# A change to a kernel

A Trainium2 kernel in raw Bass. Each change is traced through the code before it is run; then its result is given, and at the end why.

## The inputs

From the reference program:

~~~python
kernel_name = 'mk_prb_d1_jaxref_r4_e641d0'
_drawn_inputs = setup_inputs
def setup_inputs(seed: int=0):
    np.random.seed(seed)
    _w = jnp.asarray
    def _L0_attn_setup():
        import jax, jax.numpy as jnp
        import numpy as np
        B, S, H, NH = (1, 1024, 256, 16)
        DH = H // NH
        def _split_heads(x):
            b, s, h = x.shape
            return jnp.transpose(x.reshape(b, s, NH, DH), (0, 2, 1, 3))
        key = jax.random.key(seed)
        ks = jax.random.split(key, 9)
        sc = 0.02
        return {'queries': jax.random.normal(ks[0], (B, S, H), jnp.float32), 'keys': jax.random.normal(ks[1], (B, S, H), jnp.float32), 'values': jax.random.normal(ks[2], (B, S, H), jnp.float32), 'Wq_w': jax.random.normal(ks[3], (H, H), jnp.float32) * sc, 'Wq_b': jax.random.normal(ks[4], (H,), jnp.float32) * sc, 'Wk_w': jax.random.normal(ks[5], (H, H), jnp.float32) * sc, 'Wk_b': jax.random.normal(ks[6], (H,), jnp.float32) * sc, 'Wv_w': jax.random.normal(ks[7], (H, H), jnp.float32) * sc, 'Wv_b': jax.random.normal(ks[8], (H,), jnp.float32) * sc}
    _L0_attn_in = _L0_attn_setup()
    def _L0_ffn_setup():
        import jax, jax.numpy as jnp
        import numpy as np
        MAX_VAL = 100.0
        key = jax.random.key(seed)
        k1, k2, k3 = jax.random.split(key, 3)
        B, S, D_IN, D_OUT = (4, 2048, 256, 256)
        x = jax.random.normal(k1, (B, S, D_IN), dtype=jnp.float32)
        weights = jax.random.normal(k2, (D_OUT, D_IN), dtype=jnp.float32)
        scale = jnp.ones((D_OUT,), dtype=jnp.float32)
        bias = jax.random.normal(k3, (D_OUT,), dtype=jnp.float32)
        return {'x': x, 'weights': weights, 'scale': scale, 'bias': bias}
    _L0_ffn_in = _L0_ffn_setup()
    _d = {'L0_attn_queries': _L0_attn_in['queries'], 'L0_attn_keys': _L0_attn_in['keys'], 'L0_attn_values': _L0_attn_in['values'], 'L0_attn_Wq_w': _L0_attn_in['Wq_w'], 'L0_attn_Wq_b': _L0_attn_in['Wq_b'], 'L0_attn_Wk_w': _L0_attn_in['Wk_w'], 'L0_attn_Wk_b': _L0_attn_in['Wk_b'], 'L0_attn_Wv_w': _L0_attn_in['Wv_w'], 'L0_attn_Wv_b': _L0_attn_in['Wv_b'], 'L0_ffn_weights': _L0_ffn_in['weights'], 'L0_ffn_scale': _L0_ffn_in['scale'], 'L0_ffn_bias': _L0_ffn_in['bias']}
    _x0 = _d['L0_attn_queries']
    _d['L0_attn_queries'] = jax.random.normal(jax.random.fold_in(jax.random.key(seed), 1), (16, 1024, 256), dtype=_x0.dtype)
    del _x0
    return _d
def setup_inputs(seed=0):
    import zlib
    import numpy as np
    out = dict(_drawn_inputs(seed))
    spreads = {'L0_ffn_scale': (1.0, 0.2)}
    factors = {'L0_attn_keys': 8.0,
     'L0_attn_values': 8.0,
     'L0_attn_Wq_w': 8.0,
     'L0_attn_Wq_b': 8.0,
     'L0_attn_Wk_w': 8.0,
     'L0_attn_Wk_b': 55.889,
     'L0_attn_Wv_w': 8.0,
     'L0_attn_Wv_b': 64.0}
    for name, (base, spread) in spreads.items():
        noise = np.random.default_rng([zlib.crc32(name.encode()), seed]).standard_normal(out[name].shape)
        drawn = base * np.exp(spread * noise) if base else spread * noise
        out[name] = jnp.asarray(drawn.astype(out[name].dtype))
    for name, factor in factors.items():
        out[name] = (out[name] * factor).astype(out[name].dtype)
    return out
~~~

## The kernel

This version passes the check below. Parts that the changes do not touch are left out, as marked.

~~~python
from contextlib import ExitStack
import concourse.bass as bass
from concourse import mybir
FP32 = mybir.dt.float32
BF16 = mybir.dt.bfloat16
FP32R = mybir.dt.float32r
ALU = mybir.AluOpType
ACT = mybir.ActivationFunctionType
AX = mybir.AxisListType
def attention_block(nc: bass.Bass, x, keys_t, values_t, wq_t, bq, wk_t, bk, wv_t, bv, wf_t, scale, bias, out):
    P = 128
    NB, S, H = x.shape
    T = keys_t.shape[1]
    NH = 16
    DH = H // NH
    EPS = 1e-5
    LIMIT = 100.0
    BANK = 512
    IC = H // P
    HALF = NH // 2
    GROUP = 4
    J = H * 4 // S * 4
    NST = S // P
    NTH = T // BANK
    NTC = T // P
    NA = S // BANK
    TERMS = (0, 0, 1)
    KTERMS = (0, 1, 0)
    KS = len(TERMS) * DH
    MROWS = 3
    KM = KS + MROWS
    SIDES = 2
    SIDE = P // SIDES
    PAIRS = HALF // SIDES
# ... lines 35 to 40 stand in the diff
    with ctx:
        def sb(name, shape, dt):
            return ctx.enter_context(nc.sbuf_tensor(name, shape, dt))
        def sem(name):
            return ctx.enter_context(nc.semaphore(name))
        recip_dram = nc.dram_tensor("recip", (HALF, S), FP32, kind="Internal").ap()
        kstack = sb("kstack", [P, NH // SIDES, T], FP32R)
        qstack = [sb(f"qstack{i}", [P, PAIRS, S], FP32R) for i in range(2)]
        kstack_f = kstack[:, :, :].bitcast(FP32)
        qstack_f = [q[:, :, :].bitcast(FP32) for q in qstack]
        vones = sb("vones", [P, NTC, NH, DH, 2], FP32)
        probs = sb("probs", [P, 2 * GROUP, 2 * BANK], FP32)
# ... lines 53 to 62 stand in the diff
        taken = sb("taken", [P, 2, BANK], FP32)
        fin = sb("fin", [P, 2, S], FP32)
        wq_sb = sb("wq_sb", [P, IC, H], FP32)
        wf_sb = sb("wf_sb", [P, IC, H], FP32)
        bias_parts = sb("bias_parts", [3, H], BF16)
        bias_ones = sb("bias_ones", [3, P], BF16)
        sums = sb("sums", [HALF * S // P, P], FP32)
        ident = sb("ident", [P, P], FP32)
# ... lines 71 to 77 left out
        rstd = sb("rstd", [P, NA, J], FP32)
        shift = sb("shift", [P, NA, J], FP32)
# ... lines 80 to 99 left out
        score_ps = [ctx.enter_context(nc.psum_tensor(f"score_ps{i}", [P, 2 * BANK], FP32)) for i in range(2)]
        value_ps = ctx.enter_context(nc.psum_tensor("value_ps", [P, BANK], FP32))
        RING = 3
        ring = [ctx.enter_context(nc.psum_tensor(f"ring{i}", [P, BANK], FP32)) for i in range(RING)]
# ... lines 104 to 112 left out
        s_ks = sem("s_ks")
# ... lines 114 to 122 left out
        s_stats = sem("s_stats")
        s_mv = sem("s_mv")
        s_rc = sem("s_rc")
        s_rstd = sem("s_rstd")
        s_xn = sem("s_xn")
        s_xT = sem("s_xT")
        s_xTc = sem("s_xTc")
        s_q = sem("s_q")
        s_qr = sem("s_qr")
        s_qc = sem("s_qc")
        s_split = sem("s_split")
# ... lines 134 to 139 stand in the diff
        s_mm = sem("s_mm")
        s_mx = sem("s_mx")
        s_mc = sem("s_mc")
        s_ms = sem("s_ms")
        s_mT = sem("s_mT")
        s_mrow = sem("s_mrow")
        s_rows = [sem(f"s_rows{i}") for i in range(2)]
        s_scores = sem("s_scores")
        s_probs = sem("s_probs")
# ... lines 149 to 158 left out
        def wait(eng, s, value):
            if not (isinstance(value, int) and value <= 0):
                eng.wait_ge(s, value)
        def quad_of(q):
            return q // (NA * NTC // 2), q // (NTC // 2) % NA, q % (NTC // 2)
        def unit_of(u):
            g, a, tp = quad_of(u // GROUP)
# ... lines 166 to 220 stand in the diff
            def load_x(b):
                sp.dma_start(xin[:, :, :, :], x[b].rearrange("(a p j) c -> p a j c", p=P, j=J)).then_inc(s_xin, 16)
            def stack_keys(oc):
                for side in range(SIDES):
                    for r, term in enumerate(KTERMS):
                        row = side * SIDE + r * DH
                        sp.dma_start(kstack_f[row:row + DH, oc * PAIRS:(oc + 1) * PAIRS, :],
                                     key_parts[term][side * SIDE:(side + 1) * SIDE, oc, :]).then_inc(s_kd, 16)
            def fixed(value):
                return value if isinstance(value, int) else sp.to_reg(value)
# ... lines 231 to 235 left out
            def spread_reciprocals(b, hh):
# ... lines 237 to 239 left out
                sp.dma_start(fin[:, 1, :], recip_dram.unsqueeze(1).broadcast_to([HALF, DH, S])).then_inc(s_spread, 16)
            def load_queries(b, hh, g):
                for side in range(SIDES):
                    for pair in (2 * g, 2 * g + 1):
                        for r, term in enumerate(TERMS):
                            row = side * SIDE + r * DH
                            sp.dma_start(qstack_f[hh][row:row + DH, pair, :],
                                         parts[side * SIDE + pair:(side + 1) * SIDE:PAIRS, term, hh, :]
                                         ).then_inc(s_load[hh][g], 16)
            def gather(b, hh, a):
                before, now = fixed((b * 2 + hh) * 16), fixed(b * 8 + hh * 4 + a + 1)
                if a == 0:
                    wait(sp, s_out, before)
                sp.wait_ge(s_taken, now)
                g = a // NA
                for side in range(SIDES):
                    row = side * SIDE + g * 2 * DH
                    sp.dma_start(fin[row:row + 2 * DH, :, (a % NA) * BANK:(a % NA + 1) * BANK],
                                 taken[side * SIDE:(side + 1) * SIDE, a % 2, :]).then_inc(s_gather[a % 2], 16)
# ... lines 259 to 265 left out
            sp.dma_start(wq_sb[:, :, :], wq_t.rearrange("(c p) o -> p c o", p=P)).then_inc(s_wq, 16)
# ... lines 267 to 272 left out
            sp.wait_ge(s_ks, NA)
            sp.wait_ge(s_ones, 3)
            for oc in range(2):
                stack_keys(oc)
# ... lines 277 to 290 stand in the diff
                    spread_reciprocals(*last)
                    fb, fh = last
# ... lines 293 to 341 stand in the diff
                    pe.wait_ge(s_probs, b * 2 * UNITS + hh * UNITS + GROUP * (q + 1))
                    if tp == 0:
                        wait(pe, s_taken, b * 8 + hh * 4 + q // 4)
                for h4 in range(GROUP):
                    side, j = h4 // 2, h4 % 2
                    mm = pe.matmul(value_ps[h4 * 32:(h4 + 1) * 32, :],
                                   vones[:, 2 * tp + c, hh * HALF + side * PAIRS + 2 * g + j, :, :],
                                   probs[:, q % 2 * GROUP + c * 2 + j, side * BANK:(side + 1) * BANK],
                                   start=(tp == 0 and c == 0), stop=(tp == NTC // 2 - 1 and c == 1))
                if c == 1:
                    mm.then_inc(s_pv, 1)
            def maxima(b, hh, n, to):
                where = place(b, hh, n)
                if where is None:
                    assert to == len(users) % RING
                    users.append(users[-RING])
                    return
                nb, nh, side, pair, st, th = where
                if n % (TILES // 2) == 0:
                    pe.wait_ge(s_load[nh][pair // 2], nb * LOADS + LOADS)
                rows = slice(side * SIDE, side * SIDE + KS)
                ps = bank(b, to, s_mx, 2 * TILES, hh * TILES + n + 1)
                pe.matmul(ps[:, :], qstack[nh][rows, pair, st * P:(st + 1) * P],
                          kstack[rows, nh * PAIRS + pair, th * BANK:(th + 1) * BANK],
                          start=True, stop=True).then_inc(s_mm, 1)
            def turn_maxima(b, hh, to):
                ps = bank(b, to, s_mrow, 2, hh + 1)
                pe.wait_ge(s_ms, b * 2 + hh + 1)
                rows = ps[0:MROWS * HALF, :].bitcast(BF16)
                for st in range(NST):
                    mm = pe.transpose(rows[:, st * P:(st + 1) * P], mparts[:, st, :, :, :], identb[:, :])
# ... lines 373 to 398 stand in the diff
            for n, (a, oc, to) in enumerate(KEY_JOBS):
                ps = bank(-1, to, s_kr, 0, n + 1)
                for ic in range(IC):
                    mm = pe.matmul(ps[:, :], wk_sb[:, ic, oc * P:(oc + 1) * P],
                                   keys_sb[:, ic, a * BANK:(a + 1) * BANK],
                                   start=(ic == 0), stop=(ic == IC - 1))
                mm.then_inc(s_kp, 1)
            pe.wait_ge(s_id, 6)
            pe.wait_ge(s_wf, 48)
# ... lines 408 to 419 stand in the diff
                for i in range(2):
                    tc = 2 * n + i
                    dst = ps[:, i * H:(i + 1) * H]
                    pe.matmul(dst, ones_row, bv_row, start=True, stop=False)
                    for ic in range(IC):
                        mm = pe.matmul(dst, vals_sb[:, ic, tc * P:(tc + 1) * P], wv_sb[:, ic, :],
                                       start=False, stop=(ic == IC - 1))
                mm.then_inc(s_vp, 1)
# ... lines 428 to 518 stand in the diff
            def reduce_bank(b, hh, n, src):
                where = place(b, hh, n)
                if where is None:
                    return
                side, pair, st, th = where[2:]
                h = side * PAIRS + pair
                dve.wait_ge(s_mm, b * 2 * TILES + hh * TILES + n + 1)
                nc.vector.tensor_reduce(mx[:, st, h, th:th + 1], ring[src][:, :], AX.X, ALU.max).then_inc(s_mx, 1)
            def split_maxima(b, hh):
                step = b * 8 + hh * 4
                dve.wait_ge(s_mx, b * 2 * TILES + (hh + 1) * TILES)
                nc.vector.tensor_reduce(mneg[:, :, :], mx[:, :, :, :], AX.X, ALU.max, negate=True).then_inc(s_mc, 1)
                whole, rest = (m[:, :, :].rearrange("p t (s i) -> p t s i", s=SIDES) for m in (mneg, mrest))
                term = [mparts[:, :, :, k, :] for k in range(MROWS)]
                wait(dve, s_mT, b * 2 + hh)
                dve.wait_ge(s_mc, step + 1)
                nc.vector.tensor_copy(term[0], whole).then_inc(s_mc, 1)
                dve.wait_ge(s_mc, step + 2)
                nc.vector.tensor_tensor(rest, whole, term[0], ALU.subtract).then_inc(s_mc, 1)
                dve.wait_ge(s_mc, step + 3)
                nc.vector.tensor_copy(term[1], rest).then_inc(s_mc, 1)
                dve.wait_ge(s_mc, step + 4)
                nc.vector.tensor_tensor(term[2], rest, term[1], ALU.subtract).then_inc(s_ms, 1)
            def statistics(b, a, j):
                if (a, j) == (0, 0):
                    dve.wait_ge(s_xin, (b + 1) * 16 + 16)
# ... lines 545 to 565 stand in the diff
            def split_keys(a):
                high, low = (part[:, :, a * BANK:(a + 1) * BANK] for part in key_parts_r)
                dve.wait_ge(s_kr, 2 * a + 2)
                nc.vector.tensor_copy(high, key_proj[a]).then_inc(s_kc, 1)
                dve.wait_ge(s_kc, a + 1)
                nc.vector.tensor_tensor(low, key_proj[a], key_parts[0][:, :, a * BANK:(a + 1) * BANK],
                                        ALU.subtract).then_inc(s_ks, 1)
            nc.vector.memset(bias_ones[:, :], 1.0).then_inc(s_ones, 1)
            nc.vector.memset(kstack_f[:, 0:PAIRS, :], 1.0).then_inc(s_ones, 1)
            ROW_TILES = [(a, j) for a in range(NA) for j in range(J)]
            for a, j in ROW_TILES:
                statistics(-1, a, j)
            dve.wait_ge(s_stats, len(ROW_TILES))
# ... lines 579 to 581 left out
            nc.vector.tensor_scalar(sign_sb, wft_sb, 0.0, 2.0, ALU.is_ge, ALU.mult).then_inc(s_sg, 1)
# ... lines 583 to 587 left out
            nc.vector.tensor_copy(parts_bf[1], bias_row).then_inc(s_bs, 1)
            dve.wait_ge(s_bs, 3)
            nc.vector.tensor_tensor(parts_bf[2], bias_row, parts_bf[1], ALU.subtract).then_inc(s_bs, 1)
# ... lines 591 to 598 stand in the diff
                ins = nc.vector.tensor_tensor(wf_sb[:, ic, :], scale_ps, sign_sb[:, ic, :], ALU.mult)
            ins.then_inc(s_ws, 1)
# ... lines 601 to 633 stand in the diff
            def tt(dst, in0, in1, op):
                return nc.gpsimd.tensor_tensor(dst, in0, in1, op)
            ones_block = C_ONE.broadcast_to([P, 2 * BANK]).rearrange("p (o s) -> p o s", o=2)
            def root(b, a):
                step = (b + 1) * 16 + a * 8
                small = [c.broadcast_to([P, J]) for c in (C_EPS, C_MHALF, C_3HALF, C_MONE)]
# ... lines 640 to 642 left out
                tt(varp[:, :], meanvar[:, a, :, 1], eps, ALU.add).then_inc(s_rc, 1)
                pool.wait_ge(s_rc, step + 1)
                tt(r, varp[:, :], mhalf, ALU.pow).then_inc(s_rc, 1)
                pool.wait_ge(s_rc, step + 2)
                tt(newton[:, :], r, r, ALU.mult).then_inc(s_rc, 1)
                pool.wait_ge(s_rc, step + 3)
                tt(newton[:, :], newton[:, :], varp[:, :], ALU.mult).then_inc(s_rc, 1)
                pool.wait_ge(s_rc, step + 4)
                tt(newton[:, :], newton[:, :], mhalf, ALU.mult).then_inc(s_rc, 1)
                pool.wait_ge(s_rc, step + 5)
                tt(newton[:, :], newton[:, :], threehalf, ALU.add).then_inc(s_rc, 1)
                pool.wait_ge(s_rc, step + 6)
                tt(r, r, newton[:, :], ALU.mult).then_inc(s_rc, 1)
                pool.wait_ge(s_rc, step + 7)
# ... lines 657 to 662 stand in the diff
                        for g in range(2):
                            wait(pool, s_load[hh][g], (b + 1) * LOADS)
                cols = slice(a * BANK, (a + 1) * BANK)
                pool.wait_ge(s_qr, (b + 1) * 4 + a * 2 + 2)
                tt(parts_r[:, 0, :, cols], proj[:, :, :], ones_block, ALU.mult).then_inc(s_qc, 1)
                pool.wait_ge(s_qc, (b + 1) * 2 + a + 1)
                tt(parts_r[:, 1, :, cols], proj[:, :, :], parts[:, 0, :, cols], ALU.subtract).then_inc(s_split, 1)
            def base(b):
# ... lines 671 to 683 stand in the diff
                pool.wait_ge(s_spread, (b * 2 + hh + 1) * 16)
                tt(fin[:, 0, :], fin[:, 0, :], fin[:, 1, :], ALU.mult).then_inc(s_norm, 1)
                pool.wait_ge(s_norm, b * 2 + hh + 1)
                pool.wait_ge(s_bcopy, b * 16 + 16)
                tt(fin[:, 1, :].rearrange("p (a q j) -> p a q j", a=NA, j=J),
                   base_cur[:, hh, :].rearrange("p (a q j) -> p a q j", a=NA, j=J),
                   fin[:, 0, :].rearrange("p (a j q) -> p a q j", a=NA, j=J), ALU.add).then_inc(s_res, 1)
            nc.gpsimd.memset(kstack_f[:, PAIRS:, :], 1.0).then_inc(s_ones, 1)
            for i, value in enumerate((EPS, -0.5, 1.5, -1.0, 1.0)):
                ins = nc.gpsimd.memset(const[:, i:i + 1], value)
            ins.then_inc(s_id, 1)
            nc.gpsimd.memset(ident[:, :], 0.0).then_inc(s_id, 1)
# ... lines 696 to 698 left out
            for m in (ident, identb):
                nc.gpsimd.affine_select(out=m[:, :], in_=m[:, :], compare_op=ALU.not_equal, fill=1.0, base=0,
                                        pattern=[[-1, P]], channel_multiplier=1).then_inc(s_id, 1)
# ... lines 702 to 717 stand in the diff
def kernel(**inputs):
    import numpy as np
    import concourse.bacc as bacc
# ... lines 721 to 744 left out
~~~

## The check

Each version is built for the chip and then run in the instruction-level simulator with its race detector on. The run must end, and the outputs must be finite and agree with the reference within bounds. A version can fail by a data race, a semaphore race, a deadlock, NaN or inf, wrong values, a read of memory that it has not written, or a refusal by the build. The simulator fills memory that was never written with NaN and refuses most reads of bytes that still belong to an earlier tile. The race detector takes semaphore waits and drains, with what follows from them, as order. Queue order serves between TensorE's matmuls and transposes, except in the row-tile case below; on another engine it does not order a compute instruction's write after an earlier compute instruction's read, whatever the distance. It also counts as data races, when nothing orders them, two engines on one PSUM bank and 32-partition quadrant, reads included; two matmuls from different row tiles of one tiling mode into one bank and quadrant; and two Pool instructions in which different Q7 cores both read or both write the same 16 partitions, the cores being counted from each operand's start partition. A wait on an engine's compute instruction covers its earlier compute instructions. Most reads of SBUF or PSUM bytes last written under another tensor's name are refused, padding included.

## Change 1, to the kernel above

~~~diff
--- before.py
+++ after.py
@@ -35,6 +35,7 @@
     LOADS = SIDES * 2 * len(TERMS) * 16
     QUADS = HALF // GROUP * NA * (NTC // 2)
     UNITS = QUADS * GROUP
+    DUOS = UNITS // 2
     TILES = HALF * NST * NTH
     EXP_SCALE = float(DH) ** -0.5
     ctx = ExitStack()
@@ -53,10 +54,10 @@
         parts = sb("parts", [P, 2, 2, S], FP32)
         parts_r = parts[:, :, :, :].bitcast(FP32R)
         proj = sb("proj", [P, 2, BANK], FP32)
-        mrows = proj[0:MROWS * HALF, :, :].rearrange("p o s -> p (o s)")
+        mrows = sb("mrows", [MROWS * HALF, S], FP32)
         xin = sb("xin", [P, NA, J, H], FP32)
         xn = sb("xn", [P, NA, J, H], FP32)
-        xnT = sb("xnT", [P, IC, BANK], FP32)
+        xnT = sb("xnT", [P, NA, IC, BANK], FP32)
         dense = sb("dense", [P, NA, 2, BANK], FP32)
         base_new = sb("base_new", [P, NA, J * H], FP32)
         base_cur = sb("base_cur", [P, NA, J * H], FP32)
@@ -134,6 +135,8 @@
         s_load = [[sem(f"s_load{i}{g}") for g in range(2)] for i in range(2)]
         s_f = sem("s_f")
         s_dense = sem("s_dense")
+        s_clip = sem("s_clip")
+        s_nrm = sem("s_nrm")
         s_base = sem("s_base")
         s_badd = sem("s_badd")
         s_bcopy = sem("s_bcopy")
@@ -166,55 +169,42 @@
             return 2 * g + u % 2, a, 2 * tp + u % GROUP // 2
         def ring_order(jobs, first):
             return [(*job, (first + n) % RING) for n, job in enumerate(jobs)]
-        AHEAD = [(kind, a, i) for a in range(NA) for kind in ("turn", "project", "dense") for i in range(2)]
-        AHEAD_UNITS = [18 + i * 3 for i in range(len(AHEAD))]
-        AHEAD_TIME = {"turn": 0.25, "project": 0.95, "dense": 1.1}
-        LEAD = 12
-        ROWS_UNIT = 60
+        AHEAD = ([("turn", a, 0) for a in range(NA)] + [("project", a, i) for a in range(NA) for i in range(2)]
+                 + [("dense", a, i) for a in range(NA) for i in range(2)])
+        AHEAD_DUOS = [1, 3, 5, 7, 10, 12, 15, 18, 21, 24]
+        LEAD = 48
+        ROWS_DUO = 22
+        RECIP_UNIT = 14
         KEY_JOBS = ring_order([(n // 2, n % 2) for n in range(2 * NTH)], 0)
         SCALE_BANK = len(KEY_JOBS) % RING
-        FIRST_JOBS = ring_order(AHEAD, len(KEY_JOBS) + 1)
-        VALUE_JOBS = ring_order([(n,) for n in range(NTC // 2)], len(KEY_JOBS) + 1 + len(AHEAD))
-        assert (len(KEY_JOBS) + 1 + len(VALUE_JOBS)) % RING == 0 and len(AHEAD) % RING == 0 and LEAD % RING == 0
-        def ring_jobs(ahead):
-            weight = [1.0] * UNITS
-            if ahead:
-                weight[:20] = [0.75] * 20
-                for job, i in zip(AHEAD, AHEAD_UNITS):
-                    weight[i] += AHEAD_TIME[job[0]]
-            steps, n, order = [], LEAD, 0
-            for i in range(UNITS):
-                upto = LEAD + round(TILES * sum(weight[:i + 1]) / sum(weight))
-                jobs = [("max", k, 0) for k in range(n, upto)]
-                n = upto
-                if ahead:
-                    jobs += [job for job, at in zip(AHEAD, AHEAD_UNITS) if at == i]
-                if i == ROWS_UNIT:
-                    jobs.append(("rows", 0, 0))
-                steps.append([(*job, (order + k) % RING) for k, job in enumerate(jobs)])
-                order += len(jobs)
-            assert n == TILES + LEAD and order % RING == 0
-            return steps
-        LAST_BANK = [next(i for i, jobs in enumerate(ring_jobs(ahead)) if ("max", TILES - 1) in [j[:2] for j in jobs])
-                     for ahead in (False, True)]
-        assert max(LAST_BANK) < ROWS_UNIT
+        VALUE_JOBS = ring_order([(n,) for n in range(NTC // 2)], len(KEY_JOBS) + 1)
+        assert (len(KEY_JOBS) + 1 + len(VALUE_JOBS)) % RING == 0 and LEAD % RING == 0
+        assert (TILES + 1) % RING == 0 and (len(AHEAD) + UNITS) % 2 == 0 and TILES == 4 * DUOS
+        assert (TILES - LEAD) // 4 < ROWS_DUO
+        def duo_maxima(d):
+            return [(LEAD + 4 * d + k, (4 * d + k + (d > ROWS_DUO)) % RING) for k in range(4)]
+        ROWS_BANK = 4 * (ROWS_DUO + 1) % RING
+        def duo_job(d):
+            return (AHEAD[AHEAD_DUOS.index(d)], AHEAD_DUOS.index(d)) if d in AHEAD_DUOS else (None, None)
+        def score_tile(u, ahead):
+            return (u + (sum(d < u // 2 for d in AHEAD_DUOS) if ahead else 0)) % 2
         def place(b, hh, n):
             if n >= TILES:
                 if hh == 1 and isinstance(b, int) and b == NB - 1:
                     return None
                 b, hh, n = (b, 1, n - TILES) if hh == 0 else (b + 1, 0, n - TILES)
-            pair, st, th, side = n // (SIDES * NST * NTH), n // (SIDES * NTH) % NST, n // SIDES % NTH, 1 - n % SIDES
+            pair, st, th, side = n // (SIDES * NST * NTH), n // (SIDES * NTH) % NST, n // SIDES % NTH, n % SIDES
             return b, hh, side, pair, st, th
         def run(eng, half_step):
-            half_step(0, 0, None, None, False)
-            half_step(0, 1, (0, 0), None, True)
+            half_step(0, 0, True, None, None, True, False)
+            half_step(0, 1, True, (0, 0), None, False, True)
             with eng.Fori(1, NB - 1) as b:
-                half_step(b, 0, (b - 1, 1), (b - 1, 0), False)
-                half_step(b, 1, (b, 0), (b - 1, 1), True)
-            half_step(NB - 1, 0, (NB - 2, 1), (NB - 2, 0), False)
-            half_step(NB - 1, 1, (NB - 1, 0), (NB - 2, 1), False)
-            half_step(None, None, (NB - 1, 1), (NB - 1, 0), False)
-            half_step(None, None, None, (NB - 1, 1), False)
+                half_step(b, 0, True, (b - 1, 1), (b - 1, 0), True, False)
+                half_step(b, 1, True, (b, 0), (b - 1, 1), False, True)
+            half_step(NB - 1, 0, True, (NB - 2, 1), (NB - 2, 0), False, False)
+            half_step(NB - 1, 1, True, (NB - 1, 0), (NB - 2, 1), False, False)
+            half_step(NB, 0, False, (NB - 1, 1), (NB - 1, 0), False, False)
+            half_step(NB, 1, False, None, (NB - 1, 1), False, False)
         block = ctx.enter_context(nc.Block())
         @block.sync
         def _(sp):
@@ -277,14 +267,18 @@
             sp.wait_ge(s_split, NA)
             load_queries(0, 0, 0)
             sp.wait_ge(s_kd, 2 * SIDES * len(KTERMS) * 16)
-            def half_step(b, hh, att, last, ahead):
+            def scored(b, hh, units):
+                now = fixed((b * 2 + hh) * UNITS + units)
+                sp.wait_ge(s_scores, now)
+            def half_step(b, hh, now, att, last, prep, ahead):
+                if now:
+                    if last:
+                        scored(*last, UNITS)
+                    load_queries(b, hh, 1)
                 if last:
                     gather(*last, 3)
-                if b is not None:
-                    load_queries(b, hh, 1)
-                if last:
                     pack_sums(*last)
-                if b is not None and hh == 0 and not (isinstance(b, int) and b == NB - 1):
+                if prep:
                     sp.wait_ge(s_badd, b * 4 + 4)
                     load_x(b + 1)
                 if last:
@@ -293,49 +287,60 @@
                     result = out[fb].rearrange("(f p j) c -> f p (j c)", f=2, p=P)[fh]
                     sp.wait_ge(s_res, fb * 2 + fh + 1)
                     sp.dma_start(result, fin[:, 1, :]).then_inc(s_out, 16)
-                if b is not None and hh == 1:
+                if now and hh == 1:
                     sp.wait_ge(s_badd, b * 4 + 4)
                     sp.dma_start(base_cur[:, :, :], base_new[:, :, :]).then_inc(s_bcopy, 16)
                 if att:
                     gather(*att, 0)
-                    gather(*att, 1)
-                if b is not None and hh == 0:
+                if now and hh == 0:
+                    if att:
+                        scored(*att, UNITS // 2)
                     load_queries(b, 1, 0)
                 if ahead:
                     sp.wait_ge(s_split, b * NA + 2 * NA)
+                    scored(*att, UNITS // 2)
                     load_queries(b + 1, 0, 0)
                 if att:
-                    gather(*att, 2)
-                if b is not None:
+                    gather(*att, 1)
+                if now:
                     sp.wait_ge(s_mrow, b * 2 + hh + 1)
                     for side in range(SIDES):
                         sp.dma_start(qstack_f[hh][side * SIDE + KS:side * SIDE + KM, :, :],
                                      mrows[side * MROWS * PAIRS:(side + 1) * MROWS * PAIRS, :]
                                      ).then_inc(s_rows[hh], 16)
+                if att:
+                    gather(*att, 2)
             run(sp, half_step)
             sp.wait_ge(s_out, NB * 2 * 16)
         @block.tensor
         def _(pe):
-            users = []
+            users, tile_users = [], []
             def bank(b, n, s, per, k, shift=0):
                 if len(users) >= RING:
                     s0, per0, k0, shift0 = users[-RING]
-                    pe.wait_ge(s0, (b + shift0) * per0 + k0)
+                    wait(pe, s0, (b + shift0) * per0 + k0)
                 assert n == len(users) % RING
                 users.append((s, per, k, shift))
                 return ring[n]
-            def scores(b, hh, u, side):
+            def tile(b, n, s, per, k, shift=0):
+                if len(tile_users) >= 2:
+                    s0, per0, k0, shift0 = tile_users[-2]
+                    wait(pe, s0, (b + shift0) * per0 + k0)
+                assert n == len(tile_users) % 2
+                tile_users.append((s, per, k, shift))
+                return score_ps[n]
+            def scores(b, hh, att, u, to):
                 pair, a, tc = unit_of(u)
-                if side == 0:
-                    if u == 0:
-                        pe.wait_ge(s_rows[hh], b * 32 + 32)
-                    wait(pe, s_probs, b * 2 * UNITS + hh * UNITS + u - 1)
-                rows = slice(side * SIDE, side * SIDE + KM)
-                mm = pe.matmul(score_ps[u % 2][:, side * BANK:(side + 1) * BANK],
-                               kstack[rows, hh * PAIRS + pair, tc * P:(tc + 1) * P],
-                               qstack[hh][rows, pair, a * BANK:(a + 1) * BANK], start=True, stop=True)
-                if side == 1:
-                    mm.then_inc(s_scores, 1)
+                ab, ah = att
+                if u == 0:
+                    pe.wait_ge(s_rows[ah], ab * 32 + 32)
+                ps = tile(b, to, s_probs, 2 * UNITS, (hh - 1) * UNITS + u + 1)
+                for side in range(SIDES):
+                    rows = slice(side * SIDE, side * SIDE + KM)
+                    mm = pe.matmul(ps[:, side * BANK:(side + 1) * BANK],
+                                   kstack[rows, ah * PAIRS + pair, tc * P:(tc + 1) * P],
+                                   qstack[ah][rows, pair, a * BANK:(a + 1) * BANK], start=True, stop=True)
+                mm.then_inc(s_scores, 1)
             def weigh(b, hh, q, c):
                 g, a, tp = quad_of(q)
                 if c == 0:
@@ -373,26 +378,28 @@
                 mm.then_inc(s_mT, 1)
             def next_batch(b, kind, a, i, to):
                 if kind == "turn":
-                    ps = bank(b, to, s_xTc, 4, a * 2 + i + 1, 1)
+                    ps = tile(b, to, s_xTc, 2, a + 1, 1)
                     pe.wait_ge(s_xn, (b + 1) * NA + a + 1)
-                    for j in range(J):
-                        mm = pe.transpose(ps[:, j * P:(j + 1) * P], xn[:, a, j, i * P:(i + 1) * P], ident[:, :])
+                    for ic in range(IC):
+                        for j in range(J):
+                            mm = pe.transpose(ps[:, ic * BANK + j * P:ic * BANK + (j + 1) * P],
+                                              xn[:, a, j, ic * P:(ic + 1) * P], ident[:, :])
                     mm.then_inc(s_xT, 1)
                 elif kind == "project":
-                    ps = bank(b, to, s_qr, 4, a * 2 + i + 1, 1)
-                    pe.wait_ge(s_xTc, (b + 1) * 4 + a * 2 + 2)
+                    ps = tile(b, to, s_qr, 4, a * 2 + i + 1, 1)
+                    pe.wait_ge(s_xTc, (b + 1) * NA + a + 1)
                     for ic in range(IC):
-                        mm = pe.matmul(ps[:, :], wq_sb[:, ic, i * P:(i + 1) * P], xnT[:, ic, :],
+                        mm = pe.matmul(ps[:, 0:BANK], wq_sb[:, ic, i * P:(i + 1) * P], xnT[:, a, ic, :],
                                        start=(ic == 0), stop=(ic == IC - 1))
                     mm.then_inc(s_q, 1)
                 else:
-                    ps = bank(b, to, s_dense, 4, a * 2 + i + 1, 1)
+                    ps = tile(b, to, s_dense, 4, a * 2 + i + 1, 1)
                     for j in range(2):
                         dst = ps[:, j * H:(j + 1) * H]
                         pe.matmul(dst, bias_ones[:, :], bias_parts[:, :], start=True, stop=False)
                         for ic in range(IC):
                             col = (i * 2 + j) * P
-                            mm = pe.matmul(dst, xnT[:, ic, col:col + P], wf_sb[:, ic, :],
+                            mm = pe.matmul(dst, xnT[:, a, ic, col:col + P], wf_sb[:, ic, :],
                                            start=False, stop=(ic == IC - 1))
                     mm.then_inc(s_f, 1)
             pe.wait_ge(s_wk, 48)
@@ -408,12 +415,12 @@
             ps = bank(-1, SCALE_BANK, s_ws, 0, 1)
             pe.matmul(ps[:, 0:H], ones_row, scale_row, start=True, stop=True).then_inc(s_sc, 1)
             pe.wait_ge(s_wq, 32)
-            for job in FIRST_JOBS:
-                if job[:3] == ("dense", 0, 0):
+            for n, job in enumerate(AHEAD):
+                if job == ("dense", 0, 0):
                     pe.wait_ge(s_bd, 16)
                     pe.wait_ge(s_ones, 3)
                     pe.wait_ge(s_ws, 1)
-                next_batch(-1, *job)
+                next_batch(-1, *job, n % 2)
             pe.wait_ge(s_wv, 48)
             for n, to in VALUE_JOBS:
                 ps = bank(-1, to, s_vr, 0, n + 1)
@@ -428,91 +435,94 @@
             pe.wait_ge(s_kd, 2 * SIDES * len(KTERMS) * 16)
             for n in range(LEAD):
                 maxima(-1, 1, TILES + n, n % RING)
-            def half_step(b, hh, att, last, ahead):
-                if b is not None and hh == 0:
+            def half_step(b, hh, now, att, last, prep, ahead):
+                if hh == 0:
                     users[-RING:] = [(s, per, k, shift - 1) for s, per, k, shift in users[-RING:]]
-                steps = ring_jobs(ahead)
-                for i in range(UNITS):
-                    q, u = i // GROUP, i % GROUP
-                    jobs = steps[i] if b is not None else []
-                    def ring_work(some):
-                        for kind, a, k, to in some:
-                            if kind == "max":
-                                maxima(b, hh, a, to)
-                            elif kind == "rows":
-                                turn_maxima(b, hh, to)
-                            else:
-                                next_batch(b, kind, a, k, to)
+                    tile_users[-2:] = [(s, per, k, shift - 1) for s, per, k, shift in tile_users[-2:]]
+                for d in range(DUOS):
+                    most = duo_maxima(d)
                     if att:
-                        scores(*att, i, 0)
-                    ring_work(jobs[0:1])
-                    if att:
-                        scores(*att, i, 1)
-                    ring_work(jobs[1:2])
-                    if u % 2 and (last if q == 0 else att):
-                        weigh(*(last if q == 0 else att), (q - 1) % QUADS, u // 2)
-                    ring_work(jobs[2:])
+                        for u in (2 * d, 2 * d + 1):
+                            scores(b, hh, att, u, score_tile(u, ahead))
+                    if now:
+                        for n, to in most[:2]:
+                            maxima(b, hh, n, to)
+                    if last if d < 2 else att:
+                        weigh(*(last if d < 2 else att), (d // 2 - 1) % QUADS, d % 2)
+                    if now:
+                        for n, to in most[2:]:
+                            maxima(b, hh, n, to)
+                        if d == ROWS_DUO:
+                            turn_maxima(b, hh, ROWS_BANK)
+                    job, n = duo_job(d)
+                    if ahead and job:
+                        next_batch(b, *job, (2 * d + 2 + n) % 2)
             run(pe, half_step)
         @block.scalar
         def _(act):
-            def exponentials(b, hh, u):
+            def exponentials(b, hh, u, src):
                 q = u // GROUP
                 if u % GROUP == 0:
                     wait(act, s_pv, b * 2 * QUADS + hh * QUADS + q - 1)
                 act.wait_ge(s_scores, b * 2 * UNITS + hh * UNITS + u + 1)
-                nc.scalar.activation(probs[:, q % 2 * GROUP + u % GROUP, :], score_ps[u % 2][:, :],
+                nc.scalar.activation(probs[:, q % 2 * GROUP + u % GROUP, :], score_ps[src][:, :],
                                      ACT.Exp, scale=EXP_SCALE).then_inc(s_probs, 1)
             def take(b, hh, a):
                 wait(act, s_gather[a % 2], (b * 4 + hh * 2 + a // 2) * 32)
                 act.wait_ge(s_pv, b * 2 * QUADS + hh * QUADS + 4 * a + 4)
                 nc.scalar.activation(taken[:, a % 2, :], value_ps[:, :], ACT.Copy).then_inc(s_taken, 1)
-            def take_job(b, hh, ahead, kind, a, i, src):
+            def take_rows(b, hh):
+                act.wait_ge(s_mT, b * 2 + hh + 1)
+                wait(act, s_rows[1 - hh], (b + hh) * 32)
+                nc.scalar.activation(mrows[:, :], ring[ROWS_BANK][0:MROWS * HALF, :].bitcast(BF16),
+                                     ACT.Copy).then_inc(s_mrow, 1)
+            def take_job(b, kind, a, i, src):
                 if kind == "turn":
-                    if i == 0:
-                        wait(act, s_f, (b + 1) * 4 + a * 2)
-                    act.wait_ge(s_xT, (b + 1) * 4 + a * 2 + i + 1)
-                    nc.scalar.activation(xnT[:, i, :], ring[src][:, :], ACT.Copy).then_inc(s_xTc, 1)
-                if kind == "project":
+                    wait(act, s_f, (b + 1) * 4 + a * 2)
+                    act.wait_ge(s_xT, (b + 1) * NA + a + 1)
+                    nc.scalar.activation(xnT[:, a, :, :], score_ps[src][:, :].rearrange("p (c s) -> p c s", c=IC),
+                                         ACT.Copy).then_inc(s_xTc, 1)
+                elif kind == "project":
                     if i == 0:
                         wait(act, s_split, (b + 1) * NA + a)
-                        if a == 0:
-                            wait(act, s_rows[0], (b + 1) * 32)
-                            wait(act, s_rows[1], b * 32)
                     act.wait_ge(s_q, (b + 1) * 4 + a * 2 + i + 1)
-                    nc.scalar.activation(proj[:, i, :], ring[src][:, :], ACT.Relu,
+                    nc.scalar.activation(proj[:, i, :], score_ps[src][:, 0:BANK], ACT.Relu,
                                          bias=bq_sb[:, i:i + 1]).then_inc(s_qr, 1)
-                if kind == "rows":
-                    act.wait_ge(s_mT, b * 2 + hh + 1)
-                    wait(act, s_split, (b + 2 if ahead else b + 1) * NA)
-                    wait(act, s_rows[1 - hh], (b + hh) * 32)
-                    nc.scalar.activation(mrows, ring[src][0:MROWS * HALF, :].bitcast(BF16),
-                                         ACT.Copy).then_inc(s_mrow, 1)
+                else:
+                    if a == 0 and i == 0:
+                        wait(act, s_badd, (b + 1) * 4)
+                    act.wait_ge(s_f, (b + 1) * 4 + a * 2 + i + 1)
+                    nc.scalar.activation(dense[:, a, i, :], score_ps[src][:, 0:BANK], ACT.Copy).then_inc(s_dense, 1)
             act.wait_ge(s_wk, 48)
             for n, (a, oc, src) in enumerate(KEY_JOBS):
                 act.wait_ge(s_kp, n + 1)
                 nc.scalar.activation(key_proj[a][:, oc, :], ring[src][:, :], ACT.Relu,
                                      bias=bk_sb[:, oc:oc + 1]).then_inc(s_kr, 1)
             act.wait_ge(s_wq, 32)
-            for kind, a, i, src in FIRST_JOBS:
-                take_job(-1, 1, True, kind, a, i, src)
+            for n, job in enumerate(AHEAD):
+                if job == ("dense", 0, 0):
+                    act.wait_ge(s_ks, NTH)
+                take_job(-1, *job, n % 2)
             act.wait_ge(s_id, 6)
             for n, src in VALUE_JOBS:
                 act.wait_ge(s_vp, n + 1)
                 nc.scalar.activation(vones[:, 2 * n:2 * n + 2, :, :, 0],
                                      ring[src][:, :].rearrange("p (i h d) -> p i h d", i=2, d=DH),
                                      ACT.Relu).then_inc(s_vr, 1)
-            def half_step(b, hh, att, last, ahead):
-                steps = ring_jobs(ahead)
-                for i in range(UNITS):
+            def half_step(b, hh, now, att, last, prep, ahead):
+                for d in range(DUOS):
                     if att:
-                        exponentials(*att, i)
-                    if b is not None:
-                        for kind, a, k, src in steps[i]:
-                            take_job(b, hh, ahead, kind, a, k, src)
-                    if last and i == GROUP - 1:
+                        for u in (2 * d, 2 * d + 1):
+                            exponentials(*att, u, score_tile(u, ahead))
+                    if last and d == 1:
                         take(*last, 3)
-                    if att and i % (4 * GROUP) == GROUP - 1 and i > GROUP:
-                        take(*att, i // (4 * GROUP) - 1)
+                    if att and d % 8 == 1 and d > 1:
+                        take(*att, d // 8 - 1)
+                    if now and d == ROWS_DUO:
+                        take_rows(b, hh)
+                    job, n = duo_job(d)
+                    if ahead and job:
+                        take_job(b, *job, (2 * d + 2 + n) % 2)
             run(act, half_step)
         @block.vector
         def _(dve):
@@ -545,21 +555,6 @@
                 nc.vector.bn_stats(stats[:, a, j, :], xin[:, a, j, :]).then_inc(s_stats, 1)
             def aggregate(a, j):
                 nc.vector.bn_aggr(meanvar[:, a, j, :], stats[:, a, j, :]).then_inc(s_mv, 1)
-            def normalise(b, a, j):
-                if (a, j) == (0, 0):
-                    wait(dve, s_base, (b + 1) * NA)
-                if j == 0:
-                    dve.wait_ge(s_rstd, (b + 1) * NA + a + 1)
-                ins = nc.vector.tensor_scalar(xn[:, a, j, :], xin[:, a, j, :], rstd[:, a, j:j + 1],
-                                              shift[:, a, j:j + 1], ALU.mult, ALU.add)
-                if j == J - 1:
-                    ins.then_inc(s_xn, 1)
-            def clip(b, a, i, src):
-                if a == 0 and i == 0:
-                    wait(dve, s_badd, (b + 1) * 4)
-                dve.wait_ge(s_f, (b + 1) * 4 + a * 2 + i + 1)
-                nc.vector.tensor_scalar(dense[:, a, i, :], ring[src][:, :], LIMIT, -LIMIT,
-                                        ALU.min, ALU.max).then_inc(s_dense, 1)
             def reciprocals(b, hh):
                 dve.wait_ge(s_pack, (b * 2 + hh + 1) * 16)
                 nc.vector.reciprocal(sums[:, :], sums[:, :]).then_inc(s_rec, 1)
@@ -591,8 +586,6 @@
             dve.wait_ge(s_sg, 1)
             nc.vector.tensor_scalar(sign_sb, sign_sb, 1.0, None, ALU.subtract).then_inc(s_sg, 1)
             dve.wait_ge(s_sg, 2)
-            for a, j in ROW_TILES:
-                normalise(-1, a, j)
             dve.wait_ge(s_sc, 1)
             scale_ps = ring[SCALE_BANK][:, 0:H]
             for ic in range(IC):
@@ -601,33 +594,24 @@
             for a in range(NTH):
                 split_keys(a)
             dve.wait_ge(s_ks, NTH)
-            for kind, a, i, src in FIRST_JOBS:
-                if kind == "dense":
-                    clip(-1, a, i, src)
             for n in range(LEAD):
                 reduce_bank(-1, 1, TILES + n, n % RING)
-            def half_step(b, hh, att, last, ahead):
-                steps = ring_jobs(ahead)
-                for i in range(UNITS):
-                    q, u = i // GROUP, i % GROUP
-                    if ahead and i < 8:
-                        statistics(b, *ROW_TILES[i])
-                    if ahead and i in (5, 9):
-                        dve.wait_ge(s_stats, (b + 1) * 8 + i - 1)
-                    if b is not None:
-                        for kind, a, k, src in steps[i]:
-                            if kind == "max":
-                                reduce_bank(b, hh, a, src)
-                                if a == TILES - 1:
-                                    split_maxima(b, hh)
-                            if kind == "dense":
-                                clip(b, a, k, src)
-                    if ahead and 5 <= i < 13:
-                        aggregate(*ROW_TILES[i - 5])
-                    if ahead and 12 <= i < 20:
-                        normalise(b, *ROW_TILES[i - 12])
-                    if last and q == 2 and u == 1:
+            def half_step(b, hh, now, att, last, prep, ahead):
+                for d in range(DUOS):
+                    if prep and d == 17:
+                        dve.wait_ge(s_stats, (b + 2) * 8)
+                    if now:
+                        for n, src in duo_maxima(d):
+                            reduce_bank(b, hh, n, src)
+                            if n == TILES - 1:
+                                split_maxima(b, hh)
+                    if last and d == RECIP_UNIT // 2:
                         reciprocals(*last)
+                    if prep and 9 <= d < 17:
+                        statistics(b, *ROW_TILES[d - 9])
+                    if prep and 17 <= d < 21:
+                        for a, j in ROW_TILES[2 * (d - 17):2 * (d - 17) + 2]:
+                            aggregate(a, j)
             run(dve, half_step)
         @block.gpsimd
         def _(pool):
@@ -657,6 +641,18 @@
                 tt(m, meanvar[:, a, :, 0], mone, ALU.mult).then_inc(s_rc, 1)
                 pool.wait_ge(s_rc, step + 8)
                 tt(m, m, r, ALU.mult).then_inc(s_rstd, 1)
+            def normalise(b, a):
+                if a == 0:
+                    wait(pool, s_base, (b + 1) * NA)
+                    wait(pool, s_xT, (b + 1) * NA)
+                pool.wait_ge(s_rstd, (b + 1) * NA + a + 1)
+                tt(xn[:, a, 0, :], xin[:, a, 0, :], rstd[:, a, 0:1].broadcast_to([P, H]), ALU.mult).then_inc(s_nrm, 1)
+                pool.wait_ge(s_nrm, (b + 1) * NA + a + 1)
+                tt(xn[:, a, 0, :], xn[:, a, 0, :], shift[:, a, 0:1].broadcast_to([P, H]), ALU.add)
+                for j in range(1, J):
+                    ins = nc.gpsimd.tensor_scalar(xn[:, a, j, :], xin[:, a, j, :], rstd[:, a, j:j + 1],
+                                                  shift[:, a, j:j + 1], ALU.mult, ALU.add)
+                ins.then_inc(s_xn, 1)
             def split_queries(b, a):
                 if a == 0:
                     for hh in range(2):
@@ -671,13 +667,17 @@
                 wait(pool, s_bcopy, (b + 1) * 16)
                 for a in range(NA):
                     pool.wait_ge(s_xn, (b + 1) * NA + a + 1)
+                    pool.wait_ge(s_dense, (b + 1) * 4 + 2 * a + 1)
                     tt(base_new[:, a, :], xin[:, a, :, :].rearrange("p j c -> p (j c)"),
                        xn[:, a, :, :].rearrange("p j c -> p (j c)"), ALU.add).then_inc(s_base, 1)
-                for a in range(NA):
                     for i in range(2):
+                        k = (b + 1) * 4 + a * 2 + i + 1
+                        nc.gpsimd.tensor_scalar(dense[:, a, i, :], dense[:, a, i, :], LIMIT, -LIMIT,
+                                                ALU.min, ALU.max).then_inc(s_clip, 1)
                         if i == 0:
                             pool.wait_ge(s_base, (b + 1) * NA + a + 1)
-                        pool.wait_ge(s_dense, (b + 1) * 4 + a * 2 + i + 1)
+                            pool.wait_ge(s_dense, k + 1)
+                        pool.wait_ge(s_clip, k)
                         part = base_new[:, a, i * BANK:(i + 1) * BANK]
                         tt(part, part, dense[:, a, i, :], ALU.add).then_inc(s_badd, 1)
             def finish(b, hh):
@@ -702,16 +702,21 @@
             for a in range(NA):
                 root(-1, a)
             for a in range(NA):
+                normalise(-1, a)
+            for a in range(NA):
                 split_queries(-1, a)
             base(-1)
-            def half_step(b, hh, att, last, ahead):
+            def half_step(b, hh, now, att, last, prep, ahead):
                 if ahead:
-                    root(b, 0)
-                    root(b, 1)
+                    split_queries(b, 0)
                 if last:
                     finish(*last)
+                if prep:
+                    for a in range(NA):
+                        root(b, a)
+                    for a in range(NA):
+                        normalise(b, a)
                 if ahead:
-                    split_queries(b, 0)
                     split_queries(b, 1)
                     base(b)
             run(pool, half_step)
~~~

### Trace

1. Hunks in order.
 - DUOS = 32 is added.
 - mrows gets its own tensor; xnT gains an NA dimension.
 - Semaphores s_clip and s_nrm are added.
 - Ring scheduling becomes duo scheduling. AHEAD is reordered (all turns, then all projects, then all denses), LEAD becomes 48, and the side order in `place` flips. `run` passes now and prep flags.
 - SP gains `scored` waits and moves gathers and loads.
 - PE moves the AHEAD jobs from the ring banks onto score_ps through `tile`.
 - ACT takes the turns as one copy of two banks, and also takes dense.
 - DVE loses normalise and clip.
 - Pool gains both of them, with a new half-step order.

2. Constants and asserts. S = T = 1024, H = 256, so NA = IC = NTH = 2, NTC = 8, J = 4, QUADS = 16, UNITS = 64, TILES = 128. The asserts give 129 % 3 = 0, (10 + 64) % 2 = 0, 128 = 4·32, 48 % 3 = 0, (4 + 1 + 4) % 3 = 0 and (128 − 48)//4 = 20 < 22. All hold.

3. Space, in bytes per partition, since the total is close.
 - kstack 32768, two qstacks 32768, probs 32768, vones 16384 and parts 16384 make 131072.
 - proj, mrows and taken add 12288, giving 143360.
 - xin, xn, xnT, dense, base_new, base_cur and fin add 57344, giving 200704.
 - wq_sb and wf_sb add 4096. bias_parts, bias_ones, sums and ident add 1792. rstd and shift add 64. The printed sum is 206656.
 - The Trainium skill's SBUF page puts the usable space near 208 KiB, so about 6,200 bytes remain for the left-out tensors. mx (512), mneg and mrest (256 each), mparts (384), identb (256), stats and the other small ones come to a few KiB at most. Lines 71–77 and 80–99 are not printed, so the sum is not closed exactly, but nothing printed exceeds the limit.

4. mrows. Does the split from proj lose an order? `take_rows` writes [24, 1024] after `s_mT` and after `wait(act, s_rows[1 - hh], (b + hh) * 32)`. At (0,1) that is 32 on s_rows[0], both DMAs of (0,0). The old s_split wait guarded only proj, which mrows no longer shares. Order is kept.

5. qstack reloads. In half_step(b,0), att = (b−1,1) reads qstack[1]. `load_queries(b, 1, 0)` follows `scored(*att, UNITS // 2)`. Units 0–31 have g = 0, so pairs 0 and 1 are free. The g = 1 load one half-step later follows `scored(*last, UNITS)`. The maxima of the old data precede those scores on the PE queue, and a wait on a PE instruction covers its earlier ones. The loads are ordered.

6. Pool normalise. The tt multiply increments s_nrm, and the wait is (b+1)·NA + a + 1, so 1 and then 2 in the prologue. The in-place add follows that wait, and the last tensor_scalar carries s_xn. Previous readers of xn are covered by `wait(pool, s_base, (b + 1) * NA)` and `wait(pool, s_xT, (b + 1) * NA)`. The operands are SBUF, as Pool requires. rstd and shift come under s_rstd.

7. Pool clip. dense is written by ACT. Pool waits for s_dense (b+1)·4 + 2a + 1 before clipping i = 0, then k + 1 before i = 1, and s_clip k before each add. The ACT rewrite waits for `s_badd`, (b+1)·4. Before the first dense copy ACT waits `s_ks, NTH`, which replaces the DVE order after split_keys.

8. The turn copies on ACT, with the reordered AHEAD. The list is now turn 0, turn 1, project (0,0), (0,1), (1,0), (1,1), dense (0,0), (0,1), (1,0), (1,1). The copy reads:
`wait(act, s_f, (b + 1) * 4 + a * 2)`
`act.wait_ge(s_xT, (b + 1) * NA + a + 1)`
Under the old order, where turn, project and dense for a = 0 came before turn for a = 1, the term a·2 named the two denses of a = 0, which had read the single xnT. Can it still be met now that the turns come first? In the prologue b = −1. Turn 0 waits for 0, which the helper skips. Turn 1 waits for s_f ≥ 0·4 + 1·2 = 2.

9. Who raises s_f? Only the dense branch of next_batch, `mm.then_inc(s_f, 1)`, once per dense job. s_f = 2 therefore needs dense (0,0) and dense (0,1), list positions 6 and 7 on PE. PE is followed through the prologue:
 - n = 0, turn 0 into score_ps[0]: no tile user yet. It waits s_xn 1, then s_xT = 1.
 - n = 1, turn 1 into score_ps[1]: no tile wait. It waits s_xn 2, then s_xT = 2.
 - n = 2, project (0,0): tile_users[-2] is turn 0, recorded as (s_xTc, 2, 1, 1), so it waits s_xTc ≥ (−1+1)·2 + 1 = 1. ACT's turn 0 copy gives that, and the project's own wait is also 1. It runs.
 - n = 3, project (0,1): tile_users[-2] is turn 1, (s_xTc, 2, 2, 1), so it waits s_xTc ≥ 2.
The second s_xTc increment is ACT's turn 1 copy, which sits behind s_f ≥ 2.

10. The cycle closes: ACT turn 1 waits for dense (0,1); PE must first pass project (0,1); project (0,1) waits for ACT turn 1. Both queues are in order for these instructions; PE's reorder window only pulls LDWEIGHTS forward, by the TensorE page of the Trainium skill. Could another path raise s_f or s_xTc? The printed code shows s_f only in the dense branch and s_xTc only in the turn copy. The helper's skip applies to values ≤ 0, and 2 is not one. Even without the tile wait, project (1,0) would need s_xTc 2 before any dense.

11. Is it reached? The events ahead of it are the key jobs, the scale matmul, root and normalise(−1). s_xn depends on s_rstd from Pool, whose inputs come from DVE statistics and aggregate; none of these needs s_f or s_xTc. On DVE, `scale_ps` waits s_sc, which PE raises before the AHEAD loop. DVE split_keys needs s_kr from the ACT key jobs, which come earlier. Pool then stops in split_queries(−1, 0) on s_qr 2, as project (0,1) never runs. SP stops on `sp.wait_ge(s_split, NA)`. Every engine ends up waiting.

12. Remaining places, briefly. Score tile parity is consistent: ten users in the prologue, then u plus the count of earlier duos, with jobs at (2d + 2 + n) % 2. Project and dense outputs stay within one bank, and turn writes four 128-column blocks in each of two. In the steady half-step the same s_f term would block again, with turn 1 at duo 3 and dense (0,1) at duo 18.

13. Weighing. No race or illegal operand was found in the printed changes. The certain fault is the stale `a * 2` in the turn's s_f wait, met in the prologue on every schedule before any output is stored. A space refusal is only a remote chance. The forecast is a hang.

Verdict before the run: it deadlocks (chance of passing: 2 in 100).

### Result

The version deadlocked.

~~~text
DeadlockException: Deadlock detected!
simulate(): machine quiescent with 21 timeline(s) still parked — deadlock:
  core 0 I-529: parked on SemWait { wait: SyncWait { sync_type: semaphore, id: 125, ant_name: Some("s_xTc"), wait_mode: sem_ge_imm, wait_value: Some(2), wait_reg: None }, receive_overhead_ns: 12 }
  core 0 I-5308: parked on SemWait { wait: SyncWait { sync_type: semaphore, id: 134, ant_name: Some("s_f"), wait_mode: sem_ge_imm, wait_value: Some(2), wait_reg: None }, receive_overhead_ns: 4 }
  core 0 I-6772: parked on SemWait { wait: SyncWait { sync_type: semaphore, id: 141, ant_name: Some("s_mm"), wait_mode: sem_ge_imm, wait_value: Some(1), wait_reg: None }, receive_overhead_ns: 7 }
  core 0 I-81: parked on SemWait { wait: SyncWait { sync_type: semaphore, id: 129, ant_name: Some("s_split"), wait_mode: sem_ge_imm, wait_value: Some(2), wait_reg: None }, receive_overhead_ns: 0 }
[cut]
~~~

## Trying a fix

Steps 8 to 10 found this cycle: the parked s_f ≥ 2 is ACT's turn 1, and s_xTc ≥ 2 is PE's project (0,1). s_split ≥ 2 holds SP and s_mm ≥ 1 DVE downstream; the rest is cut. The wait must count only earlier batches' denses.

~~~diff
--- before.py
+++ after.py
@@ -479,5 +479,5 @@
             def take_job(b, kind, a, i, src):
                 if kind == "turn":
-                    wait(act, s_f, (b + 1) * 4 + a * 2)
+                    wait(act, s_f, (b + 1) * 4)
                     act.wait_ge(s_xT, (b + 1) * NA + a + 1)
                     nc.scalar.activation(xnT[:, a, :, :], score_ps[src][:, :].rearrange("p (c s) -> p c s", c=IC),
~~~

In the prologue the value becomes 0 and is skipped, so both turns finish. Later, (b + 1) * 4 covers every earlier project and dense reading xnT, and those denses precede the turns on PE. No count or space changes. Recounted tile users, s_split, s_badd and s_load waits show no second cycle. The remaining risk is a race the hang hid, perhaps through left-out aliases of setup tensors, since normalise and the turns now run earlier. Chance of passing: 80 in 100.

The patched version passed the check.

The run confirms that the one changed wait cures the deadlock; the patched version was not run on a chip. It gives up no part of the change. By the check's rule the next `s_xT` wait already covers the earlier batches' denses, which PE issues before the new turns, so the wait adds no order. The alias risk guessed at left-out lines did not show.

## Why change 1 failed

A wait is satisfiable only if the increments it counts can be issued before the waiting instruction acts; the new order put the denses that turn 1 counts behind turn 1's own copy. Before the change, turn, project and dense alternated per `a` over a single `xnT`, so the two denses of `a` = 0 already stood before turn 1. A chip would hang too (not run): the Trainium skill's debugging page names unsatisfiable semaphore waits as a cause of hangs.

The trace in hindsight. The forecast of a hang was right, and steps 8 to 10 decided it. Step 3 rested on left-out tensors and said so; the patched version, whose only difference is one wait, settles the space doubt and leaves no fault that the check finds in the places closed by steps 4 to 7 and 12. Step 11's stop of SP on s_split agrees with the message; its Pool stop on s_qr is not in the printed lines. Step 12's repeat of the block in the loop, turn 1 at duo 3 against dense (0,1) at duo 18, was never reached: not run.

To carry over. When jobs are reordered or a buffer gains a slot per index, recompute each old reuse wait for the first trip and for the loop, and check that every increment it counts can be issued before the waiting instruction on the new order.
